# A change to a kernel

A Trainium2 kernel in Tile. Each change is traced through the code before it is run; then its result is given, and at the end why.

## The inputs

From the reference program:

~~~python
kernel_name = 'mk_gnn_ffn_d4_gnn_r16_ae2ca6'
~~~

The reference program's inputs, by name, type and shape:

~~~text
x: float32 [3125, 256]
src: int32 [100000]
dst: int32 [100000]
edge_attr_2: float32 [100000, 2]
edge_attr_3: float32 [100000, 3]
edge_weight: float32 [100000]
L0_gnn_W: float32 [256, 256]
L0_gnn_b: float32 [256]
L0_gnn_W1: float32 [256, 256]
L0_gnn_b1: float32 [256]
L0_gnn_W2: float32 [256, 256]
L0_gnn_b2: float32 [256]
L0_ffn_router_w: float32 [8, 256]
L0_ffn_w1: float32 [8, 256, 256]
L0_ffn_b1: float32 [8, 256]
L0_ffn_w2: float32 [8, 256, 256]
L0_ffn_b2: float32 [8, 256]
L1_gnn_W_forward: float32 [64, 256]
L1_gnn_W_reverse: float32 [64, 256]
L1_gnn_attn_forward: float32 [1, 4, 64]
L1_ffn_Wr: float32 [256, 8]
L1_ffn_br: float32 [8]
L1_ffn_ln_g: float32 [8, 256]
L1_ffn_ln_b: float32 [8, 256]
L1_ffn_W1: float32 [8, 256, 1024]
L1_ffn_b1: float32 [8, 1024]
L1_ffn_W2: float32 [8, 1024, 256]
L1_ffn_b2: float32 [8, 256]
L2_gnn_W: float32 [256, 256]
L2_gnn_a_src: float32 [8, 32]
L2_gnn_a_dst: float32 [8, 32]
L2_gnn_edge_W: float32 [256, 3]
L2_gnn_edge_b: float32 [256]
L2_gnn_bias: float32 [256]
L2_ffn_Wg: float32 [8, 256]
L2_ffn_bg: float32 [8]
L2_ffn_W1: float32 [8, 1024, 256]
L2_ffn_b1: float32 [8, 1024]
L2_ffn_W2: float32 [8, 256, 1024]
L2_ffn_b2: float32 [8, 256]
L3_gnn_W: float32 [3, 256, 256]
L3_gnn_b: float32 [3, 256]
L3_ffn_gate_w: float32 [256, 8]
L3_ffn_gate_b: float32 [8]
L3_ffn_w1: float32 [8, 256, 1024]
L3_ffn_b1: float32 [8, 1024]
L3_ffn_w2: float32 [8, 1024, 256]
L3_ffn_b2: float32 [8, 256]
~~~

## The kernel

This version passes the check below. Parts that the changes do not touch are left out, as marked.

~~~python
import math
from contextlib import ExitStack, contextmanager
import concourse.bass as bass
import concourse.tile as tile
from concourse import mybir
from concourse._compat import with_exitstack
from concourse.bass import ds
from concourse import bass_isa
F32 = mybir.dt.float32
BF16 = mybir.dt.bfloat16
F32R = mybir.dt.float32r
I32 = mybir.dt.int32
AF = mybir.ActivationFunctionType
OP = mybir.AluOpType
AX = mybir.AxisListType
PE = mybir.EngineType.PE
SP = mybir.EngineType.SP
DVE = mybir.EngineType.DVE
ACT = mybir.EngineType.Activation
PSUM = bass.MemoryType.PSUM
DRAM = bass.MemoryType.DRAM
P = 128
N = 3125
NT = 25
LAST = N - (NT - 1) * P
D = 256
NE = 8
E = 100000
EP = 125
EC = 800
TP = 80
TC = E // TP
CH = 4
G = CH * P
NU = (E + NT * (G - 1)) // G
NCK = NU * CH
# ... lines 37 to 42 left out
NKB = (E // P + NBLK + NT * (CH - 1)) // CH * CH
# ... lines 44 to 49 left out
ER = 100
# ... lines 51 to 56 left out
GT = 256
# ... lines 58 to 64 left out
class Net:
    def __init__(self, ctx, tc, a, out):
        self.ctx, self.tc, self.nc, self.a, self.out = ctx, tc, tc.nc, a, out
        self.const = ctx.enter_context(tc.tile_pool(name="const", bufs=1))
        self.dram = ctx.enter_context(tc.tile_pool(name="dram", bufs=1, space=DRAM))
        self.small = ctx.enter_context(tc.tile_pool(name="small", bufs=2))
        self.n_loads = 0
    def constants(self):
        nc, const = self.nc, self.const
# ... lines 74 to 81 left out
        self.identb = const.tile([P, P], BF16, name="identb")
        nc.vector.tensor_copy(self.identb, self.ident)
        self.before = const.tile([P, P], F32, name="before")
        nc.vector.tensor_scalar(self.before, jmp, 0.0, None, op0=OP.is_gt)
# ... lines 86 to 107 left out
        nc.vector.tensor_scalar(out, in_, add, at_least, op0=OP.add, op1=OP.max)
        nc.scalar.activation(out, out, AF.Sqrt)
        nc.vector.reciprocal(out, out)
    def layernorm(self, src, dst, after=None):
# ... lines 112 to 117 left out
        for t0 in range(0, NT, 5):
            for t in range(t0, t0 + 5):
                st = self.small.tile([P, 6], F32, name="ln_st", bufs=4)
# ... lines 121 to 134 left out
    def transposed(self, src, dst, psum, n=NT):
# ... lines 136 to 147 left out
    def normal(self, prep, at, scale=None):
        nc, src = self.nc, self.x
# ... lines 150 to 152 left out
        def stats(t):
            if prep is not None:
                prep(t)
            st = self.small.tile([P, 6], F32, name="ln_st", bufs=4)
# ... lines 157 to 172 left out
        def row(t, out):
            nc.scalar.activation(out, src[:, t, :], AF.Identity, scale=rstd[:, t : t + 1],
                                 bias=far[:, t : t + 1])
        return [(at, stats), (at + 1, root), (at + 2, inverse)], at + 7, row, mv, rstd
    def front(self, pool, xn, psum, prep, each, first=None, then=()):
        nc = self.nc
        stages, at, norm, mv, rstd = self.normal(prep, 0 if first is None else 1)
        if first is not None:
            stages.append((0, first))
        rows, pts, xTs = {}, {}, {}
        def normed(t):
            rows[t] = pool.tile([P, D], F32, name="ln_x", bufs=3) if xn is None else xn[:, t, :]
            norm(t, rows[t])
        def turned(t):
            pts[t] = psum.tile([P, 2, P], F32, name="ps_tr", bufs=2)
            row = rows.pop(t)
            for k in range(2):
                nc.tensor.transpose(pts[t][:, k, :], row[:, k * P : (k + 1) * P], self.ident)
# ... lines 191 to 199 left out
    def split(self, pool, src, parts, name):
        nc = self.nc
        nc.vector.tensor_copy(parts[0], src)
        rest = pool.tile(list(src.shape), F32, name=name)
        nc.vector.tensor_tensor(rest, src, parts[0], op=OP.subtract)
        nc.vector.tensor_copy(parts[1], rest)
        nc.vector.tensor_tensor(rest, rest, parts[1], op=OP.subtract)
        nc.vector.tensor_copy(parts[2], rest)
    def one_hots(self, pool, name, out, of, n, bufs=2):
# ... lines 209 to 219 left out
    def in_order(self, *engines):
        traced = self.nc.cur_bb.bb.instructions
        before = traced[-1] if len(traced) else None
        yield
        start = next((i + 1 for i in reversed(range(len(traced))) if traced[i] is before), 0)
        last = {}
        for ins in list(traced[start:]):
            if ins.engine not in engines or isinstance(ins, mybir.InstTensorLoad):
                continue
            if ins.engine in last:
                self.tc.add_manual_dep(
                    ins, last[ins.engine].name,
                    mybir.DependencyInfo(mybir.DependencyClass.NoSync, mybir.DependencyReason.DATA),
                    reason="in the order written")
            last[ins.engine] = ins
    def load_regs(self, engine, of, u, n, after, most=NT - 1):
# ... lines 236 to 242 left out
    def load_reg(self, engine, u, after, of=None, most=NT - 1):
        return self.load_regs(engine, self.tid if of is None else of, u, 1, after, most)[0]
# ... lines 245 to 248 left out
    def sort_edges(self):
        nc, tc, a = self.nc, self.tc, self.a
        self.tables = self.dram.tile([2 * (E + G), 8], F32, name="sorted_d")
        with tc.tile_pool(name="sg", bufs=1) as keep:
            with tc.tile_pool(name="sd", bufs=1) as pool:
                self.x = self.const.tile([P, NT, D], F32, name="x")
                rows = [self.x.rearrange("p t d -> p (t d)")[:ER, i * EC // ER * EP : (i + 1) * EC // ER * EP]
                        .rearrange("p (r e) -> p r e", e=EP) for i in range(5)]
                self.rank_constants(pool)
                with tc.tile_pool(name="sl", bufs=1) as lp, \
                        tc.tile_pool(name="sd_ps", bufs=1, space=PSUM) as psum:
                    wrong = self.out_of_order(lp, psum, rows)
                self.blank_chunks(pool)
                v = nc.values_load(wrong[0:1, 0:1], min_val=0, max_val=E)
                with tc.If(v > 0):
                    self.table_of_edges(1)
                    self.sort_by_dst(self.tables[E + G :])
# ... lines 266 to 285 stand in the diff
        nc, tc, a = self.nc, self.tc, self.a
        table = self.tables[part * (E + G) : (part + 1) * (E + G)]
        def flat(name, w=1):
            return bass.AP(tensor=a[name].tensor, offset=a[name].offset, ap=[[TC * w, TP], [1, TC * w]])
        with tc.tile_pool(name="te", bufs=1) as pool:
            pay = pool.tile([TP, TC, 8], F32, name="pay_d")
            at = pool.tile([TP, TC, 3], F32, name="at")
            nc.sync.dma_start(out=at.rearrange("p c w -> p (c w)"), in_=flat("edge_attr_3", 3))
            nc.scalar.copy(pay[:, :, 0:3], at)
            at2 = pool.tile([TP, TC, 2], F32, name="at2")
            nc.sync.dma_start(out=at2.rearrange("p c w -> p (c w)"), in_=flat("edge_attr_2", 2))
            nc.scalar.copy(pay[:, :, 6:8], at2)
            for i, name in ((3, "edge_weight"), (4, "src"), (5, "dst")):
                k = pool.tile([TP, TC], F32 if i == 3 else I32, name=name)
                nc.sync.dma_start(out=k, in_=flat(name))
                nc.scalar.copy(pay[:, :, i], k)
            nc.sync.dma_start(out=table[:E].rearrange("(p c) w -> p c w", p=TP), in_=pay)
            pad = pool.tile([P, CH, 8], F32, name="pad")
            nc.vector.memset(pad, 0.0)
            nc.sync.dma_start(out=table[E:].rearrange("(p c) w -> p c w", p=P), in_=pad)
    def out_of_order(self, pool, psum, rows):
        nc, a = self.nc, self.a
        NR = EC // ER
# ... lines 309 to 313 left out
        d = a["dst"]
# ... lines 315 to 320 left out
        src = pool.tile([ER, NR, EP], I32, name="srcs")
        nc.sync.dma_start(out=src, in_=flat("src"))
        nc.scalar.dma_start(out=rows[2], in_=flat("edge_weight"))
        at = pool.tile([ER, NR, EP, 2], F32, name="rows_at")
# ... lines 325 to 331 left out
        wrong = self.const.tile([P, 1], I32, name="wrong")
        nc.vector.tensor_copy(wrong, ps)
        nc.scalar.copy(rows[0], key[:, :, :EP])
        nc.vector.tensor_copy(rows[1], src)
        for i in range(2):
            nc.gpsimd.tensor_copy(rows[3 + i], at[:, :, :, i])
        return wrong
    def rows_of_table(self, pool, table, rows):
        nc = self.nc
        NR = EC // ER
        with self.tc.tile_pool(name="rt", bufs=1) as pool:
            part = pool.tile([ER, NR, EP * 8], F32, name="rt_rows")
            nc.sync.dma_start(out=part, in_=table[:E].rearrange("(r q e) w -> q r (e w)", q=ER, e=EP))
            of = part.rearrange("q r (e w) -> q r e w", w=8)
            for i, k in enumerate((5, 4, 3, 6, 7)):
                nc.vector.tensor_copy(rows[i], of[:, :, :, k])
    def blank_chunks(self, pool):
        nc = self.nc
        self.chunks = self.dram.tile([P * NKB, 5], F32, name="chunks")
# ... lines 351 to 357 left out
    def sort_by_dst(self, table):
        nc, tc = self.nc, self.tc
        B = 16
        tabs = [table] + [self.dram.tile([E, 8], F32, name=f"radix{i}") for i in range(3)]
        with tc.tile_pool(name="rx", bufs=1) as pool, tc.tile_pool(name="rx_ps", bufs=1, space=PSUM) as psum:
            one = pool.tile([EP, EC], F32, name="rx_one")
            nc.vector.memset(one, 1.0)
            for i in range(3):
                pay = pool.tile([EP, EC, 8], F32, name="rx_pay")
                nc.sync.dma_start(out=pay, in_=tabs[i][:E].rearrange("(p c) w -> p c w", p=EP))
                ki = pool.tile([EP, EC], I32, name="rx_key")
                nc.vector.tensor_copy(ki, pay[:, :, 5])
                di = pool.tile([EP, EC], I32, name="rx_digit")
                nc.vector.tensor_scalar(di, ki, 4 * i, B - 1, op0=OP.arith_shift_right, op1=OP.bitwise_and)
                dg = pool.tile([EP, EC], F32, name="rx_df")
                nc.vector.tensor_copy(dg, di)
# ... lines 374 to 376 left out
                for b in range(B):
                    m = pool.tile([EP, EC], F32, name="rx_m", bufs=2)
                    nc.vector.tensor_scalar(m, dg, float(b), None, op0=OP.is_equal)
# ... lines 380 to 392 left out
                nc.vector.tensor_tensor(first, first, tot, op=OP.subtract)
                nc.vector.tensor_tensor(first[:EP], first[:EP], ps[:EP], op=OP.add)
                for b in range(B):
                    m = pool.tile([EP, EC], F32, name="rx_m", bufs=2)
                    nc.vector.tensor_scalar(m, dg, float(b), first[:EP, b : b + 1], op0=OP.is_equal, op1=OP.mult)
                    nc.vector.tensor_tensor(rank, rank, m, op=OP.add)
                row = pool.tile([EP, EC], I32, name="rx_row")
                nc.vector.tensor_copy(row, rank)
                to = tabs[i + 1]
                for c in range(EC):
                    sc = nc.gpsimd.indirect_dma_start(
                        out=to, out_offset=bass.IndirectOffsetOnAxis(ap=row[:, c : c + 1], axis=0),
                        in_=pay[:, c, :], in_offset=None)
# ... lines 406 to 412 stand in the diff
        ps = psum.tile([P, NT], F32, name="ps_tot")
        nc.tensor.matmul(ps, self.ones[:NT], dn, start=True, stop=True)
        n = pool.tile([P, NT], F32, name="gd_n")
        nc.vector.tensor_copy(n, ps)
        gi = pool.tile([P, NT], I32, name="groups_i")
        nc.vector.tensor_scalar(gi, ps, float(G - 1), None, op0=OP.add)
        gj = pool.tile([P, NT], I32, name="groups_j")
        nc.vector.tensor_scalar(gj, gi, G.bit_length() - 1, None, op0=OP.arith_shift_right)
        groups = pool.tile([P, NT], F32, name="groups")
        nc.vector.tensor_scalar(groups, gj, 1.0, None, op0=OP.max)
        start = pool.tile([P, NT], F32, name="start")
        nc.vector.tensor_tensor_scan(start, self.ones[:, :NT], groups, 0.0, OP.mult, OP.add)
        self.n_groups = const.tile([1, 1], I32, name="n_groups")
        nc.vector.tensor_copy(self.n_groups, start[0:1, NT - 1 :])
        nc.vector.tensor_tensor(start, start, groups, op=OP.subtract)
        short = pool.tile([P, NT], F32, name="gd_short")
        nc.vector.scalar_tensor_tensor(short, groups, -float(G), n, op0=OP.mult, op1=OP.add)
        iu = self.ki[:, :NU]
        tf = pool.tile([P, NU], F32, name="gd_tf")
        nc.vector.memset(tf, 0.0)
        es = pool.tile([P, NU], F32, name="gd_es")
        nc.vector.tensor_scalar(es, iu, float(G), None, op0=OP.mult)
        end = pool.tile([P, NU], F32, name="gd_end")
        nc.vector.tensor_copy(end, n[:, 0:1].to_broadcast([P, NU]))
        for b in range(1, NT):
            at = pool.tile([P, NU], F32, name="gd_at", bufs=2)
            nc.vector.tensor_scalar(at, iu, start[:, b : b + 1], None, op0=OP.is_ge)
            nc.vector.tensor_tensor(tf, tf, at, op=OP.add)
            nc.vector.scalar_tensor_tensor(es, at, short[:, b - 1 : b], es, op0=OP.mult, op1=OP.add)
            nc.vector.scalar_tensor_tensor(end, at, n[:, b : b + 1], end, op0=OP.mult, op1=OP.add)
        nc.vector.tensor_scalar(es, es, float(E), None, op0=OP.min)
        self.tid_d = const.tile([1, NU], I32, name="tid_d")
        nc.vector.tensor_copy(self.tid_d, tf[0:1])
        self.goes_d = const.tile([P, NU + 1], F32, name="goes_d")
        nc.vector.memset(self.goes_d, 0.0)
        nc.vector.tensor_tensor(self.goes_d[:, 1:NU], tf[:, 1:], tf[:, : NU - 1], op=OP.is_equal)
        over = pool.tile([1, NU], F32, name="gd_over")
# ... lines 450 to 452 left out
        self.to_d = const.tile([1, NU], I32, name="to_d")
        nc.vector.tensor_tensor(self.to_d, over, tf[0:1], op=OP.add)
        other = pool.tile([1, 1], F32, name="gd_other")
# ... lines 456 to 480 stand in the diff
        j = pool.tile([P, CH], F32, name="gd_j")
        nc.vector.tensor_scalar(j, self.pidx.to_broadcast([P, CH]), float(CH), None, op0=OP.mult)
        nc.vector.tensor_tensor(j, j, self.iota[:, :CH], op=OP.add)
        nc.vector.tensor_tensor(rawg[:, :, :, 3], j[:, None, :].to_broadcast([P, NU, CH]),
                                end[:, :, None].to_broadcast([P, NU, CH]), op=OP.is_lt)
        code = pool.tile([P, NU, CH], F32, name="gd_code")
        iub = iu1[:, :, None].to_broadcast([P, NU, CH])
        nc.vector.tensor_tensor(code, rawg[:, :, :, 5], iub, op=OP.add)
        nc.vector.tensor_tensor(code, code, rawg[:, :, :, 3], op=OP.mult)
        nc.vector.tensor_tensor(code, code, iub, op=OP.subtract)
        self.codes = self.dram.tile([NUP * G + 2], F32, name="codes")
        more = (NUP - NU) * CH
        ends = pool.tile([P, more], F32, name="gd_ends")
        nc.vector.memset(ends, -1e6)
        nc.sync.dma_start(out=self.codes[0:1].rearrange("(a b) -> a b", a=1), in_=ends[0:1, 0:1])
        nc.sync.dma_start(out=self.codes[NU * G + 1 : NUP * G + 1].rearrange("(p b) -> p b", p=P), in_=ends)
        nc.sync.dma_start(out=self.codes[NUP * G + 1 :].rearrange("(a b) -> a b", a=1), in_=ends[0:1, 0:1])
        nc.sync.dma_start(out=self.codes[1 : NU * G + 1].rearrange("(u p c) -> p u c", p=P, c=CH), in_=code)
        di = pool.tile([P, NCK], I32, name="tb_ri")
        nc.vector.tensor_copy(di, raw[:, :, 5])
        dj = pool.tile([P, NCK], I32, name="tb_i")
        nc.vector.tensor_scalar(dj, di, P - 1, None, op0=OP.bitwise_and)
        lo = const.tile([P, NCK], F32, name="lo_d")
        nc.vector.tensor_copy(lo, dj)
        nc.vector.scalar_tensor_tensor(lo, lo, 1.0, raw[:, :, 3], op0=OP.add, op1=OP.mult)
        nc.vector.tensor_scalar(lo, lo, 1.0, None, op0=OP.subtract)
        self.lo_d = lo
    def edge_rows(self, pool):
        nc = self.nc
        self.lo_rows = self.dram.tile([NCK, P], BF16, name="lo_rows")
        lo_b = pool.tile([P, NCK], BF16, name="er_lo")
        nc.vector.tensor_copy(lo_b, self.lo_d)
        self.att_rows = self.dram.tile([NCK * 9, P], BF16, name="att_rows")
        parts = pool.tile([P, NU, 9, CH], BF16, name="er_parts")
        att = self.raw_g[:, :, 0:3].rearrange("p (u c) a -> p u a c", c=CH)
        self.split(pool, att, [parts[:, :, 3 * i : 3 * i + 3, :] for i in range(3)], "tb_cnt")
        pf = parts.rearrange("p u r c -> p (u r c)")
        self.er_all = self.dram.tile([P, NCK * 10], BF16, name="er_all")
        nc.sync.dma_start(out=self.er_all[:, :NCK], in_=lo_b)
        nc.sync.dma_start(out=self.er_all[:, NCK:], in_=pf)
    def penalties(self, pool):
        nc = self.nc
        NH = NUP // 2
        self.pens = self.dram.tile([NUP * 2, LP], F32, name="pens")
        co = pool.tile([NH, 2, G + 2], F32, name="pn_co")
        for i in range(2):
            nc.sync.dma_start(out=co[:, i], in_=bass.AP(
                tensor=self.codes.tensor, offset=self.codes.offset + i * NH * G, ap=[[G, NH], [1, G + 2]]))
        pen = pool.tile([NH, 2, 2, LP], F32, name="pn_pen")
        nc.vector.memset(pen, 0.0)
        for s in range(2):
            c = co[:, :, s * GH : s * GH + GH + 2]
            nc.vector.tensor_tensor(pen[:, :, s, : GH + 1], c[:, :, : GH + 1], c[:, :, 1:], op=OP.is_equal)
            nc.vector.tensor_tensor(pen[:, :, s, GH + 1 : GH + 3], c[:, :, 0:2], c[:, :, GH:], op=OP.is_equal)
        nc.vector.tensor_scalar(pen, pen, 1.0, BIG, op0=OP.subtract, op1=OP.mult)
        for i in range(2):
            for j in range(2):
                for q in range(4):
                    at = self.pens.offset + (i * NH * 2 + 4 * q + 2 * j) * LP
                    nc.sync.dma_start(
                        out=bass.AP(tensor=self.pens.tensor, offset=at, ap=[[2 * SB * LP, NH // SB], [1, 2 * LP]]),
# ... lines 542 to 558 stand in the diff
        nc = self.nc
        NS = len(UPTO)
        R = 3 * 32
# ... lines 562 to 571 left out
        for r in range(3):
            nc.vector.tensor_copy(df[:, r, :NT], self.ident[:, :NT])
            nc.vector.tensor_tensor(df[:, r, 1:NT], df[:, r, 1:NT], self.ident[:, : NT - 1], op=OP.subtract)
# ... lines 575 to 577 left out
        nc.vector.tensor_scalar(q5, self.iota[:EP, :NT], float(J5), self.pidx[:EP], op0=OP.mult, op1=OP.subtract)
# ... lines 579 to 586 left out
        same = pool.tile([EP, J5], F32, name="rk_same")
# ... lines 588 to 607 left out
        edges = pool.tile([NT, NS], F32, name="rk_edges")
        for i, u in enumerate(UPTO):
            nc.vector.memset(edges[:, i : i + 1], float(EP * u))
        half = pool.tile([P, NT], F32, name="rk_half")
        nc.vector.tensor_scalar(half, self.iota[:, :NT], -1.0, 0.5, op0=OP.mult, op1=OP.add)
        self.rank_const = rep, dif, same, halfg, halfn, byte, beforeb, c125, edges, half, zb
    def ranks(self, keep, rows):
        nc, tc, const = self.nc, self.tc, self.const
        NS = len(UPTO)
        R = 3 * 32
        J5 = 5
        rep, dif, same, halfg, halfn, byte, beforeb, c125, edges, half, zb = self.rank_const
# ... lines 620 to 622 left out
        row = keep.tile([EP, EC], I32, name="tb_row")
        self.pay, self.row, self.hi, self.lo = pay, row, hi, lo
        self.ki = keep.tile([P, NKB], F32, name="bk_k")
        nc.gpsimd.iota(self.ki, pattern=[[1, NKB]], base=0, channel_multiplier=0,
                       allow_small_or_imprecise_dtypes=True)
        with ExitStack() as st:
            mp = st.enter_context(tc.tile_pool(name="rk", bufs=1))
# ... lines 630 to 633 left out
            with tc.tile_pool(name="rk_tp", bufs=2, space=PSUM) as psum:
                H = EC // 2
                for i in (0, 1):
                    for h in range(2):
                        pt = psum.tile([EP, H], F32, name="rk_pt")
                        for q in range(4):
                            nc.tensor.transpose(pt[:, q * ER : (q + 1) * ER], rows[i][:, 4 * h + q, :],
                                                self.ident[:ER, :ER])
                        nc.vector.tensor_copy(ints[i][:, h * H : (h + 1) * H], pt)
# ... lines 643 to 647 left out
            psum = st.enter_context(tc.tile_pool(name="rk_ps", bufs=1, space=PSUM))
            sp = tc.tile_pool(name="rs", bufs=1)
# ... lines 650 to 657 left out
            if True:
# ... lines 659 to 679 left out
                mp = st.enter_context(tc.tile_pool(name="re", bufs=1))
                pn = psum.tile([NT, 2, NT], F32, name="rk_n")
# ... lines 682 to 746 left out
                last = mp.tile([NT, 1], F32, name="rk_last")
# ... lines 748 to 793 left out
                for i in (2, 3, 4):
                    for h in range(2):
                        pt = psum.tile([EP, H], F32, name="rk_pf", bufs=2)
# ... lines 797 to 817 left out
    def degrees(self, pool, psum):
# ... lines 819 to 837 left out
        for c0 in range(0, EC, JB):
# ... lines 839 to 855 left out
        pt = pool.tile([P, 2 * NT], F32, name="deg_sums")
# ... lines 857 to 877 left out
    def places_of_blocks(self, pool, psum, goes_on, to_i):
# ... lines 879 to 886 left out
        ki = self.ki
# ... lines 888 to 891 left out
        for h in range(4):
# ... lines 893 to 903 left out
            end = pool.tile([P, N2], F32, name="bk_end", bufs=2)
# ... lines 905 to 912 left out
        self.tiles = self.dram.tile([1, NKB + NKB // CH], I32, name="tiles")
# ... lines 914 to 919 left out
    def blocks(self):
        nc, tc = self.nc, self.tc
        SP = mybir.EngineType.SP
        self.mats = self.dram.tile([NBLK + 1, P, 2, P], F32, name="mats")
        with tc.tile_pool(name="bk", bufs=1) as pool, ExitStack() as st, \
# ... lines 925 to 929 left out
            with tc.tile_pool(name="bt", bufs=1) as tp:
# ... lines 931 to 934 left out
            last = []
            NS = len(UPTO)
# ... lines 937 to 948 left out
            def build(parts, between):
# ... lines 950 to 983 left out
                def products(k):
                    c0 = k % 4
# ... lines 986 to 994 left out
                def sums(k, ps):
                    for i in range(2):
# ... lines 997 to 1000 left out
                        if (k + i) % 4 == 0:
                            regs[:] = self.load_regs(SP, to_i, k, 4, last[-8] if len(last) >= 8 else None, NBLK)
# ... lines 1003 to 1007 left out
                        last.append(o)
# ... lines 1009 to 1016 left out
                with self.in_order(PE, DVE, ACT, SP):
# ... lines 1018 to 1042 left out
            with ExitStack() as more:
                for k0, k1 in TAILS:
                    more.enter_context(tc.If(n > k0))
                    build([(k0, k1)], lambda i: None)
    def first_layer(self, xp, psum):
        nc, a = self.nc, self.a
        self.xw = self.dram.tile([P, NT, D], F32, name="xw")
        w = xp.tile([P, 2, D], F32, name="w", bufs=1)
        nc.scalar.dma_start(out=w, in_=a["L0_gnn_W"].rearrange("(k p) f -> p k f", p=P))
        norm = self.layernorm(self.x, None, self.ranked)
        for t in range(NT):
            xn = xp.tile([P, D], F32, name="xn")
            norm(t, xn)
            ps = psum.tile([P, 2, P], F32, name="ps_tr")
            for k in range(2):
                nc.tensor.transpose(ps[:, k, :], xn[:, k * P : (k + 1) * P], self.ident)
            xT = xp.tile([P, 2, P], F32, name="xT")
            self.copy(t, xT, ps)
            py = psum.tile([P, D], F32, name="ps_y")
            for k in range(2):
                nc.tensor.matmul(py, xT[:, k, :], w[:, k, :], start=k == 0, stop=k == 1)
            y = xp.tile([P, D], F32, name="y0")
            self.copy(t + 1, y, py)
            nc.scalar.dma_start(out=self.xw[:, t, :], in_=y)
    def gcn_inputs(self):
        nc, tc, a = self.nc, self.tc, self.a
        self.l0 = ExitStack()
        loads = []
        if True:
            keep = self.l0.enter_context(tc.tile_pool(name="l0", bufs=1, side="right"))
# ... lines 1073 to 1082 left out
                     nc.vector.tensor_tensor(self.x, self.x, b2[:, None, :].to_broadcast([P, NT, D]), op=OP.add)]
            self.first_inputs = w1, bc, y
            self.before_build = {SP: loads, DVE: ready}
# ... lines 1086 to 1091 stand in the diff
            w2 = gp.tile([P, 2, D], F32, name="w2")
# ... lines 1093 to 1099 stand in the diff
                    of = self.mats[:NBLK].rearrange("(i j) p m n -> j m p i n", j=NT)[t, 1]
                    for i in range(0, NT, NT if t else 5):
                        i1 = i + (NT if t else 5)
                        (nc.scalar if i == 5 or i == 15 else nc.sync).dma_start(out=m[:, i:i1], in_=of[:, i:i1])
# ... lines 1104 to 1113 stand in the diff
                    ps = psum.tile([P, 2, P], F32, name="ps_tr")
                    for k in range(2):
                        nc.tensor.transpose(ps[:, k, :], acc[:, k * P : (k + 1) * P], self.ident)
                        nc.vector.tensor_scalar(hT[:, k, t * P : (t + 1) * P], ps[:, k, :],
                                                bc[:, 0, k : k + 1], None, op0=OP.add)
                for n0 in range(0, NT * P, 512):
                    n1 = min(n0 + 512, NT * P)
                    for f in range(2):
                        ps = psum.tile([P, 512], F32, name="ps_h")
# ... lines 1123 to 1127 left out
            self.l0.close()
            outs = st.enter_context(tc.tile_pool(name="l0ops", bufs=2, space=PSUM))
# ... lines 1130 to 1158 left out
    def softmax8(self, pool, lg):
# ... lines 1160 to 1163 left out
        nc.vector.tensor_tensor(p, lg, m[:, :, None].to_broadcast([P, NT, NE]), op=OP.subtract)
# ... lines 1165 to 1182 left out
    def top2(self, pool, p):
        nc = self.nc
        m1, oh1, _ = self.top(pool, p, "t1")
        p2 = pool.tile([P, NT, NE], F32, name="t_rest")
        nc.vector.scalar_tensor_tensor(p2, oh1, -3e38, p, op0=OP.mult, op1=OP.add)
        m2, oh2, _ = self.top(pool, p2, "t2")
# ... lines 1189 to 1200 left out
    def pair_of_scores(self, pool, lg):
        nc = self.nc
        m1, oh1, m2, oh2 = self.top2(pool, lg)
        nc.vector.tensor_tensor(m2, m2, m1, op=OP.subtract)
# ... lines 1205 to 1209 left out
    def slots(self, pool, keep, psum, oh1, oh2, numbers):
# ... lines 1211 to 1218 left out
        pn = psum.tile([P, NT, NE], F32, name="ps_n", bufs=1)
# ... lines 1220 to 1235 left out
        row = pool.tile([P, NT, NE], F32, name="sl_row")
# ... lines 1237 to 1240 left out
        slot = pool.tile([P, 2, NT], F32, name="sl_s")
# ... lines 1242 to 1267 left out
        tiles = pool.tile([P, P], BF16, name="sl_tiles")
        self.nc.scalar.copy(tiles, self.iota)
        return values, tiles
    def members(self, pool, keep, psum, slot, n, numbers):
        nc = self.nc
        k = slot.shape[1]
        values, tiles = numbers
        J = n * GT // P
# ... lines 1276 to 1284 left out
        pt = psum.tile([P, 3, J], F32, name="ps_tok", bufs=1)
# ... lines 1286 to 1311 left out
    def experts(self, eid, tok, to, xrows, ybuf, pre, b, F, act, usual, scale_shift=None, gated=False,
                between=None):
        nc, a = self.nc, self.a
        SP = mybir.EngineType.SP
        FP = F // P
        per = 1 if gated else 2
        with ExitStack() as st:
            tc = self.tc
            wp = st.enter_context(tc.tile_pool(name="ew", bufs=3))
            hp = st.enter_context(tc.tile_pool(name="eh", bufs=2))
# ... lines 1322 to 1324 left out
            last = []
            def group(u):
# ... lines 1327 to 1338 left out
                    h = wp.tile([P, 2], F32, name="es")
                    last[-1] = nc.sync.dma_start(
                        out=h, in_=scale_shift[1][:, ds(r, 1), :].rearrange("p o k -> p (o k)"))
                xb = hp.tile([P, GJ, D + gated], F32, name="xb", bufs=3)
                for j in range(GJ):
                    self.gather(xb[:, j, :], xrows, tok[:, GJ * u + j : GJ * u + j + 1])
                xe = hp.tile([P, 2, GT], F32, name="xe")
                for k in range(2):
                    pt = psum.tile([P, GT], F32, name="ps_tr")
                    for j in range(GJ):
                        nc.tensor.transpose(pt[:, j * P : (j + 1) * P], xb[:, j, k * P : (k + 1) * P], self.ident)
                    if scale_shift is None:
                        self.copy(k, xe[:, k, :], pt)
                    else:
                        nc.vector.tensor_scalar(xe[:, k, :], pt, g[:, k : k + 1], h[:, k : k + 1],
                                                op0=OP.mult, op1=OP.add)
                hT = hp.tile([P, FP, GT], F32, name="hT")
                for f in range(FP):
                    ps = psum.tile([P, GT], F32, name="ps_h", bufs=3)
# ... lines 1358 to 1361 left out
                yb = hp.tile([P, GJ, D], F32, name="yb", bufs=3)
                for j in range(GJ):
# ... lines 1364 to 1368 left out
                    if gated:
                        nc.vector.tensor_scalar(yb[:, j, :], yb[:, j, :], xb[:, j, D:], None, op0=OP.mult)
                        self.finite(hp, yb[:, j, :])
                for j in range(GJ):
# ... lines 1373 to 1376 left out
                    tc.declare_no_dep(sc.ins, group=f"outputs{pre}", reason="rows of other tokens")
# ... lines 1378 to 1383 left out
            with ExitStack() as more:
                for u0, u1 in zip(usual, usual[1:]):
                    more.enter_context(tc.If(n > u0))
                    last.clear()
                    for u in range(u0, u1):
                        group(u)
    def expert_buffers(self, pool):
        nc = self.nc
        zero = pool.tile([P, D], F32, name="slot_zero")
        nc.vector.memset(zero, 0.0)
        self.xrows = [self.dram.tile([NT * P, D], F32, name=f"xrows{i}") for i in range(3)]
        self.ybuf = [self.dram.tile([2 * NT * P, D], F32, name=f"ybuf{i}") for i in range(3)]
        self.xgated = self.dram.tile([NT * P, D + 1], F32, name="xgated")
        self.ygated = self.dram.tile([NT * P, D], F32, name="ygated")
        for t in range(0, NT, 5):
            nc.scalar.dma_start(out=self.ygated.rearrange("(t p) d -> p t d", p=P)[:, t : t + 5, :],
                                in_=zero[:, None, :].to_broadcast([P, 5, D]))
        for yb in self.ybuf:
            for i in range(2):
                nc.scalar.dma_start(out=yb[((i + 1) * NT - 1) * P + LAST : (i + 1) * NT * P],
                                    in_=zero[: P - LAST])
    def routed(self, layer, prep, first=None):
        nc, tc, a = self.nc, self.tc, self.a
        st = ExitStack()
        xp = st.enter_context(tc.tile_pool(name="ex", bufs=1, side="right"))
        with tc.tile_pool(name="exn", bufs=1) as np_, \
                tc.tile_pool(name="exps", bufs=2, space=PSUM) as psum:
            xn = (np_ if layer else xp).tile([P, NT, D], F32, name="xn")
# ... lines 1412 to 1416 left out
            m1, oh1, m2, oh2 = (self.pair_of_scores if layer == 2 else self.pair_of_probs)(xp, lg)
# ... lines 1418 to 1427 left out
            tok, to, eid = self.slots(np_, xp, psum, oh1, oh2, numbers)
        self.chosen = st, xn, m1, m2, tok, to, eid
    def moe(self, layer, then):
        nc, tc, a = self.nc, self.tc, self.a
# ... lines 1432 to 1442 stand in the diff
        else:
            self.experts(eid, tok, to, xrows, ybuf, "L2_ffn_W", "L2_ffn_b", 1024, AF.Relu, USUAL_NG)
        yp = st.enter_context(tc.tile_pool(name="ey", bufs=3, side="right"))
        of = ybuf.rearrange("(i t p) d -> p i t d", i=2, p=P)
# ... lines 1447 to 1456 left out
        then(prep, st)
    def attention(self, prep, before):
# ... lines 1459 to 1462 left out
        stash = self.dram.tile([NKB // CH, P, CH * TW], F32, name="stash")
        rows = self.dram.tile([NKB, P], BF16, name="src_rows")
        QS = 4
        with ExitStack() as st:
            keep = st.enter_context(tc.tile_pool(name="l1", bufs=1))
# ... lines 1468 to 1473 left out
            with tc.tile_pool(name="l1x", bufs=1) as xp, \
                    tc.tile_pool(name="l1t", bufs=4) as tp, \
                    tc.tile_pool(name="l1xps", bufs=2, space=PSUM) as psum:
                ch = xp.tile([P, NKB, 5], F32, name="ch")
                nc.sync.dma_start(out=ch, in_=self.chunks.rearrange("(p c) w -> p c w", p=P))
                for k0 in range(0, NKB, P):
                    n = min(P, NKB - k0)
                    pt = psum.tile([P, P], F32, name="ps_r")
                    nc.tensor.transpose(pt[:n], ch[:, k0 : k0 + n, 0], self.ident)
                    row = tp.tile([P, P], BF16, name="row")
                    nc.scalar.copy(row[:n], pt[:n])
                    nc.scalar.dma_start(out=rows[k0 : k0 + n], in_=row[:n])
                nc.scalar.copy(lo, ch[:, :, 1])
                nc.scalar.copy(ab, ch[:, :, 3:5])
                w = xp.tile([P, 2, 2 * TW], F32, name="w")
# ... lines 1489 to 1491 left out
                at = xp.tile([O, H], F32, name="at")
                nc.sync.dma_start(out=at, in_=a["L1_gnn_attn_T"])
                for i, name in enumerate(("L1_gnn_W_forward", "L1_gnn_W_reverse")):
                    wr = xp.tile([O, D], F32, name="wr", bufs=2)
# ... lines 1496 to 1509 left out
                self.front(xp, None, psum, prep, each, then=(kept,))
            before.close()
            late = st.enter_context(tc.tile_pool(name="l1e", bufs=1))
# ... lines 1513 to 1517 left out
            def settle(k0, k1, i):
                e = ex[:, k0:k1, :]
                nc.vector.scalar_tensor_tensor(e, e, 0.2, e, op0=OP.mult, op1=OP.max)
                no = late.tile([P, NKB - USUAL_NKB], F32, name="none")
# ... lines 1522 to 1528 stand in the diff
                    for i, (k0, k1) in parts.items():
                        done[k1 // CH - 1] = (k0, k1, i)
                    ohs, gs, regs, last = {}, {}, {}, {}
                    for q in range(q0, q1 + 2):
                        if q < q1:
                            lb = gp.tile([P, G], BF16, name="lb")
                            nc.sync.dma_start(out=lb, in_=row_bcast(rows, G, q * G))
                            oh = mp.tile([P, G], F32, name="ot")
                            nc.vector.tensor_scalar(oh, lb, self.pidx, None, op0=OP.is_equal)
                            ohs[q] = oh
                            regs[q] = self.load_regs(PE, src_tile, q * CH, CH, last.get(q - 3))
                        if q0 <= q - 1 < q1:
                            oh = ohs.pop(q - 1)
                            ps = psum.tile([P, CH, 256], F32, name="ps_g")
                            for c, r in enumerate(regs.pop(q - 1)):
                                last[q - 1] = nc.tensor.matmul(
# ... lines 1545 to 1547 left out
                        if q0 <= q - 2 < q1:
# ... lines 1549 to 1553 left out
                                                    op=OP.mult)
                            m = mp.tile([P, CH, TW], F32, name="m")
                            nc.gpsimd.tensor_tensor(m, f[:, :, 0, :], f[:, :, 1, :], op=OP.add)
                            nc.scalar.copy(ex[:, k : k + CH, :], m[:, :, O:])
# ... lines 1558 to 1563 stand in the diff
                with tc.If(n > USUAL_NKB):
                    messages(USUAL_NKB // CH, NKB // CH, {QS: (USUAL_NKB, NKB)})
            best = self.small.tile([P, H], F32, name="l1_best")
            most = self.small.tile([P, H], F32, name="l1_most")
# ... lines 1568 to 1573 left out
            flat = acc.rearrange("p t d -> p (t d)")
            with tc.tile_pool(name="l1s", bufs=4) as sp, tc.tile_pool(name="l1w", bufs=1) as wp, \
                    tc.tile_pool(name="l1ps", bufs=4, space=PSUM) as psum:
# ... lines 1577 to 1586 stand in the diff
                            oh = sp.tile([P, CH, P], F32, name="oh")
                            if q % 3 == 2:
                                ab1 = sp.tile([P, CH, P], F32, name="oh_abs", bufs=2)
# ... lines 1590 to 1607 left out
                        if q0 <= q - 2 < q1:
                            r = self.load_reg(DVE, q - 2, adds[-4] if len(adds) >= 4 else None, dst_tile)
                            sl = flat[:, ds(r * AW, AW)]
                            adds.append(nc.vector.tensor_tensor(sl, sl, pss.pop(q - 2), op=OP.add))
# ... lines 1612 to 1617 stand in the diff
                    sums(USUAL_NKB // CH, NKB // CH)
            rec = self.small.tile([P, NT, H], F32, name="l1_rec")
            nc.vector.tensor_scalar(rec, acc[:, :, H * O : H * O + H], 1e-10, None, op0=OP.add)
            nc.vector.reciprocal(rec, rec)
            self.in_norm = self.const.tile([P, NT], F32, name="in_norm")
# ... lines 1623 to 1628 left out
    def gat_constants(self, pool, psum):
        nc = self.nc
        H, R = 8, P
# ... lines 1632 to 1650 left out
        of = pool.tile([P, 1], F32, name="c_of")
        nc.vector.scalar_tensor_tensor(of, group, 2.0, bits[1], op0=OP.mult, op1=OP.add)
# ... lines 1653 to 1660 left out
        nc.vector.tensor_tensor(self.halves[:, 0, :], self.halves[:, 0, :], self.halves[:, 1, :], op=OP.subtract)
# ... lines 1662 to 1671 left out
        pt = psum.tile([H, R], F32, name="c_pt")
        nc.tensor.transpose(pt, self.of_head, self.ident[:R, :R])
        self.to_rows = pool.tile([H, R], F32, name="c_to_rows")
        nc.vector.tensor_copy(self.to_rows, pt)
    def gat(self, prep, before):
# ... lines 1677 to 1681 left out
        R = P
        SP = mybir.EngineType.SP
        self.tid = self.tid_d
        idx, lo = self.idx_d, self.lo_d
        table = self.dram.tile([NT * P, TW], F32, name="table2")
        rows = self.dram.tile([NT * P, 2, D], F32, name="rows2")
        kept = self.dram.tile([P, NT, D], F32, name="kept")
        with ExitStack() as st:
            keep = st.enter_context(tc.tile_pool(name="l2", bufs=1))
# ... lines 1691 to 1705 left out
            with tc.tile_pool(name="l2x", bufs=1) as xp, \
                    tc.tile_pool(name="l2t", bufs=3) as tp, \
                    tc.tile_pool(name="l2xps", bufs=2, space=PSUM) as psum:
# ... lines 1709 to 1740 left out
            with tc.tile_pool(name="l2g", bufs=1) as gp, tc.tile_pool(name="l2i", bufs=3) as ip, \
# ... lines 1742 to 1783 left out
                    at = ip.tile([27, G], BF16, name="at")
# ... lines 1785 to 1798 left out
                def encode(k):
                    at = ins[k][2]
                    ersk[k] = []
                    for h in range(2):
                        er = op.tile([P, G], F32, name="er", bufs=4)
# ... lines 1804 to 1890 left out
                def back(b):
                    al, pen, _ = part[b]
# ... lines 1893 to 1945 left out
                        same = bp.tile([H, 1], F32, name="same")
# ... lines 1947 to 2084 left out
    def hops(self, prep, before):
        nc, tc, a = self.nc, self.tc, self.a
        with ExitStack() as st:
            keep = st.enter_context(tc.tile_pool(name="l3h", bufs=1))
# ... lines 2089 to 2093 left out
            stages, at, norm, _, _ = self.normal(prep, 0, self.out_norm)
            rows = {}
            def row(t):
                rows[t] = keep.tile([P, D], F32, name="hn", bufs=4)
# ... lines 2098 to 2109 left out
    def hops_with(self, parts, w, b, of):
        nc, tc = self.nc, self.tc
        with ExitStack() as st:
            keep = st.enter_context(tc.tile_pool(name="l3", bufs=1))
            gp = st.enter_context(tc.tile_pool(name="l3g", bufs=3))
            op = st.enter_context(tc.tile_pool(name="l3o", bufs=3))
            psum = st.enter_context(tc.tile_pool(name="l3ps", bufs=2, space=PSUM))
            def rows():
# ... lines 2118 to 2133 left out
            for i in range(3):
# ... lines 2135 to 2160 left out
                def turned(t):
                    acc = state[t]
                    pt = psum.tile([P, 2, P], F32, name="ps_tr")
# ... lines 2164 to 2192 left out
    def switch(self):
        nc, tc, a = self.nc, self.tc, self.a
        with ExitStack() as st:
            xp = st.enter_context(tc.tile_pool(name="s", bufs=1))
            self.finite_constants(xp)
            with tc.tile_pool(name="sx", bufs=1) as np_, \
# ... lines 2199 to 2205 left out
                prb, oh, _ = self.top(np_, p, "t1")
# ... lines 2207 to 2215 left out
                pn = psum.tile([P, NT, NE], F32, name="ps_n", bufs=1)
# ... lines 2217 to 2243 left out
                of = np_.tile([P, NT, NE], F32, name="of")
# ... lines 2245 to 2307 left out
    same = ["L0_gnn_W", "L0_gnn_W1", "L0_gnn_W2", "L0_gnn_b2", "L0_ffn_w1", "L0_ffn_w2", "L0_ffn_b2",
            "L1_gnn_W_forward", "L1_gnn_W_reverse", "L1_ffn_Wr", "L1_ffn_br", "L1_ffn_W1", "L1_ffn_W2",
            "L1_ffn_b2", "L2_gnn_edge_b", "L2_gnn_bias", "L2_ffn_bg", "L2_ffn_b2", "L3_gnn_W", "L3_gnn_b",
            "L3_ffn_gate_w", "L3_ffn_gate_b", "L3_ffn_w1", "L3_ffn_w2", "L3_ffn_b2", "L2_gnn_a_src",
            "L2_gnn_a_dst"]
# ... lines 2313 to 2343 left out
~~~

## The check

Each version is built for the chip and then run in the instruction-level simulator with its race detector on. The run must end, and the outputs must be finite and agree with the reference within bounds. A version can fail by a data race, a semaphore race, a deadlock, NaN or inf, wrong values, a read of memory that it has not written, or a refusal by the build. The simulator fills memory that was never written with NaN and refuses most reads of bytes that still belong to an earlier tile. Tile gives a tile its slot at its first write; tiles of one tag take their slots in the order in which the code first writes them, while other ready work may be reordered; a deadlock over slots is found when the kernel is built. The race detector takes semaphore waits and drains, with what follows from them, as order. Queue order serves between TensorE's matmuls and transposes, except in the row-tile case below; on another engine it does not order a compute instruction's write after an earlier compute instruction's read, whatever the distance. It also counts as data races, when nothing orders them, two engines on one PSUM bank and 32-partition quadrant, reads included; two matmuls from different row tiles of one tiling mode into one bank and quadrant; and two Pool instructions in which different Q7 cores both read or both write the same 16 partitions, the cores being counted from each operand's start partition. A wait on an engine's compute instruction covers its earlier compute instructions. Most reads of SBUF or PSUM bytes last written under another tensor's name are refused, padding included.

## Change 1, to the kernel above

~~~diff
--- before.py
+++ after.py
@@ -266,20 +266,16 @@
                     self.rows_of_table(pool, self.tables[E + G :], rows)
                 self.ranks(keep, rows)
             self.load_x()
-            with tc.tile_pool(name="sr", bufs=1) as early:
-                with tc.tile_pool(name="st", bufs=1) as gpool, \
-                        tc.tile_pool(name="st_ps", bufs=1, space=PSUM) as psum, \
-                        tc.tile_pool(name="l0x", bufs=2) as xp, tc.tile_pool(name="l0xps", bufs=2, space=PSUM) as xpsum:
-                    starts = self.groups_of_dst(early, gpool, psum, wrong)
-                    self.first_layer(xp, xpsum)
-                    self.table_of_edges(0)
-                    self.load_groups(early, starts)
-                with tc.tile_pool(name="dg", bufs=1) as pool, \
-                        tc.tile_pool(name="dg_ps", bufs=1, space=PSUM) as psum:
-                    self.expert_buffers(pool)
-                    self.degrees(pool, psum)
-                    self.codes_of_groups(pool)
-                    self.edge_rows(pool)
+            with tc.tile_pool(name="st", bufs=1) as gpool, \
+                    tc.tile_pool(name="st_ps", bufs=1, space=PSUM) as psum, \
+                    tc.tile_pool(name="l0x", bufs=2) as xp, tc.tile_pool(name="l0xps", bufs=2, space=PSUM) as xpsum:
+                self.groups_of_dst(gpool, psum, wrong)
+                self.first_layer(xp, xpsum)
+                self.table_of_edges(0)
+            with tc.tile_pool(name="dg", bufs=1) as pool, \
+                    tc.tile_pool(name="dg_ps", bufs=1, space=PSUM) as psum:
+                self.expert_buffers(pool)
+                self.degrees(pool, psum)
             self.gcn_inputs()
             self.blocks()
     def table_of_edges(self, part):
@@ -406,7 +402,7 @@
                     tc.declare_no_dep(sc.ins, group=f"radix{i}", reason="rows of other edges")
                     tc.add_to_no_dep_group(f"radix{i}", sc.ins)
         nc.sync.dma_start(out=table[:E], in_=tabs[3])
-    def groups_of_dst(self, early, pool, psum, wrong):
+    def groups_of_dst(self, pool, psum, wrong):
         nc, const = self.nc, self.const
         dn = pool.tile([NT, NT], F32, name="gd_dn")
         nc.vector.tensor_scalar(dn, self.ident[:NT, :NT], self.sizes, None, op0=OP.mult)
@@ -456,25 +452,28 @@
         nc.vector.tensor_scalar(other, wrong[0:1], 0.0, float(E + G), op0=OP.is_gt, op1=OP.mult)
         es_i = const.tile([1, NU], I32, name="es_d")
         nc.vector.tensor_scalar(es_i, es[0:1], other, None, op0=OP.add)
-        left = early.tile([P, NU], F32, name="gd_left")
+        left = pool.tile([P, NU], F32, name="gd_left")
         nc.vector.tensor_tensor(left, end, es, op=OP.subtract)
-        iu1 = early.tile([P, NU], F32, name="gd_iu1")
-        nc.vector.tensor_scalar(iu1, iu, 1.0, None, op0=OP.add)
-        self.left, self.iu1 = left, iu1
-        return es_i
-    def load_groups(self, early, es_i):
+        self.left = self.dram.tile([P, NU], F32, name="left_d")
+        nc.sync.dma_start(out=self.left, in_=left)
+        self.starts = es_i
+    def load_groups(self, pool):
         nc = self.nc
         SP = mybir.EngineType.SP
-        raw = early.tile([P, NCK, 8], F32, name="raw_d")
-        rawg = raw.rearrange("p (u c) w -> p u c w", c=CH)
+        self.raw_g = pool.tile([P, NCK, 8], F32, name="raw_d")
+        rawg = self.raw_g.rearrange("p (u c) w -> p u c w", c=CH)
         last = []
         for u in range(NU):
-            r = self.load_reg(SP, u, last[u - 8] if u >= 8 else None, es_i, 2 * E + G)
+            r = self.load_reg(SP, u, last[u - 8] if u >= 8 else None, self.starts, 2 * E + G)
             last.append(nc.sync.dma_start(
                 out=rawg[:, u], in_=self.tables[ds(r, G), :].rearrange("(p c) w -> p c w", c=CH)))
-        self.raw_g = raw
+            yield
     def codes_of_groups(self, pool):
-        nc, const, raw, end, iu1 = self.nc, self.const, self.raw_g, self.left, self.iu1
+        nc, const, raw = self.nc, self.const, self.raw_g
+        end = pool.tile([P, NU], F32, name="gd_left")
+        nc.sync.dma_start(out=end, in_=self.left)
+        iu1 = pool.tile([P, NU], F32, name="gd_iu1")
+        nc.vector.tensor_scalar(iu1, self.ki[:, :NU], 1.0, None, op0=OP.add)
         rawg = raw.rearrange("p (u c) w -> p u c w", c=CH)
         self.idx_d = const.tile([P, NCK], I32, name="idx_d")
         nc.vector.tensor_copy(self.idx_d, raw[:, :, 4])
@@ -542,17 +541,17 @@
                         in_=pen[4 * j + q :: SB, i].rearrange("u s w -> u (s w)"))
     def rows_of_edges(self, pool, psum):
         nc = self.nc
-        er = pool.tile([P, NCK * 10], BF16, name="er")
-        nc.scalar.dma_start(out=er, in_=self.er_all)
         i = 0
-        for src, dst, n in ((er[:, :NCK], self.lo_rows, NCK), (er[:, NCK:], self.att_rows, NCK * 9)):
+        for src, dst, n in ((self.er_all[:, :NCK], self.lo_rows, NCK), (self.er_all[:, NCK:], self.att_rows, NCK * 9)):
             for c0 in range(0, n, P):
                 m = min(P, n - c0)
-                pt = psum.tile([P, P], BF16, name="ps_h")
-                nc.tensor.transpose(pt[:m], src[:, c0 : c0 + m], self.identb)
+                er = pool.tile([P, P], BF16, name="er", bufs=4)
+                nc.sync.dma_start(out=er[:, :m], in_=src[:, c0 : c0 + m])
+                pt = psum.tile([P, P], BF16, name="ps_h", bufs=2)
+                nc.tensor.transpose(pt[:m], er[:, :m], self.identb)
                 row = pool.tile([P, P], BF16, name="er_row", bufs=4)
                 self.copy(i, row[:m], pt[:m])
-                nc.scalar.dma_start(out=dst[c0 : c0 + m], in_=row[:m])
+                nc.sync.dma_start(out=dst[c0 : c0 + m], in_=row[:m])
                 i += 1
                 yield
     def rank_constants(self, pool):
@@ -1086,6 +1085,8 @@
     def gcn(self):
         nc, tc, a = self.nc, self.tc, self.a
         w1, bc, y = self.first_inputs
+        self.edges = ExitStack()
+        groups = self.load_groups(self.edges.enter_context(tc.tile_pool(name="sr", bufs=1)))
         with ExitStack() as st:
             gp = st.enter_context(tc.tile_pool(name="l0g", bufs=1))
             gT = gp.tile([P, 2, NT * P], F32, name="hT")
@@ -1093,7 +1094,6 @@
             nc.scalar.dma_start(out=w2, in_=a["L0_gnn_W2"].rearrange("(k p) f -> p k f", p=P))
             with tc.tile_pool(name="l0h", bufs=1) as hp, \
                     tc.tile_pool(name="l0hps", bufs=2, space=PSUM) as psum:
-                rows = self.rows_of_edges(hp, psum)
                 hT = hp.tile([P, 2, NT * P], F32, name="h7T")
                 for t in range(NT):
                     m = hp.tile([P, NT, P], F32, name="m", bufs=3)
@@ -1104,10 +1104,8 @@
                     pa = psum.tile([P, D], F32, name="ps_a")
                     for i in range(NT):
                         nc.tensor.matmul(pa, m[:, i, :], y[:, i, :], start=i == 0, stop=i == NT - 1)
-                    for _ in range(3):
-                        next(rows, None)
-                    if t == 2:
-                        self.penalties(hp)
+                    for _ in range(NU // NT + 1):
+                        next(groups, None)
                     acc = hp.tile([P, D], F32, name="acc", bufs=2)
                     nc.vector.tensor_tensor(acc, pa, y[:, t, :], op=OP.add)
                     nc.vector.tensor_scalar(acc, acc, self.dinv[:, t : t + 1], None, op0=OP.mult)
@@ -1432,11 +1430,17 @@
         st, xn, m1, m2, tok, to, eid = self.chosen
         xrows, ybuf = self.xrows[layer], self.ybuf[layer]
         if layer == 0:
+            cp = self.edges.enter_context(tc.tile_pool(name="cg", bufs=1))
             def between(u):
+                if u == 1:
+                    self.codes_of_groups(cp)
+                if u == 3:
+                    self.edge_rows(cp)
                 if u < 5:
                     part = self.x[:, 5 * u : 5 * u + 5, :]
                     nc.vector.tensor_tensor(part, part, xn[:, 5 * u : 5 * u + 5, :], op=OP.add)
             self.experts(eid, tok, to, xrows, ybuf, "L0_ffn_w", "L0_ffn_b", 256, AF.Gelu, USUAL_NG, between=between)
+            self.edges.close()
         elif layer == 1:
             self.experts(eid, tok, to, xrows, ybuf, "L1_ffn_W", "L1_ffn_b", 1024, AF.Gelu, USUAL_NG,
                          (a["L1_ffn_ln_g"], a["L1_ffn_ln_b"]))
@@ -1522,7 +1526,8 @@
                 nc.vector.tensor_scalar(no[:, : k1 - k0], lo[:, k0:k1], 0.0, -BIG, op0=OP.is_lt, op1=OP.mult)
                 nc.vector.tensor_tensor(e, e, no[:, : k1 - k0, None].to_broadcast([P, k1 - k0, H]), op=OP.add)
                 nc.vector.tensor_reduce(top[:, i, :], e.rearrange("p c h -> p h c"), AX.X, OP.max)
-            with tc.tile_pool(name="l1g", bufs=6) as gp, tc.tile_pool(name="l1m", bufs=4) as mp, \
+            with tc.tile_pool(name="pn", bufs=1) as pp, \
+                    tc.tile_pool(name="l1g", bufs=6) as gp, tc.tile_pool(name="l1m", bufs=4) as mp, \
                     tc.tile_pool(name="l1gps", bufs=4, space=PSUM) as psum:
                 def messages(q0, q1, parts):
                     done = {}
@@ -1558,6 +1563,7 @@
                             nc.sync.dma_start(out=stash[q - 2], in_=m)
                             if q - 2 in done:
                                 settle(*done[q - 2])
+                self.penalties(pp)
                 part = USUAL_NKB // QS
                 messages(0, USUAL_NKB // CH, {i: (i * part, (i + 1) * part) for i in range(QS)})
                 n = nc.values_load(self.n_chunks_i[0:1, 0:1], min_val=0, max_val=NKB)
@@ -1577,10 +1583,13 @@
                 rhss = [wp.tile([P, CH, AW], F32, name=f"rhs{i}") for i in range(4)]
                 for t in rhss:
                     nc.gpsimd.memset(t[:, :, AW - 1 :], 1.0)
+                rows = self.rows_of_edges(sp, psum)
                 def sums(q0, q1):
                     adds, pss = [], {}
                     for q in range(q0, q1 + 2):
                         k = q * CH
+                        if q % 3 == 0:
+                            next(rows, None)
                         if q < q1:
                             m = sp.tile([P, CH, TW], F32, name="ms", bufs=6)
                             nc.sync.dma_start(out=m, in_=stash[q])
@@ -1612,6 +1621,8 @@
                 exps(0, 64)
                 exps(64, USUAL_NKB)
                 sums(0, USUAL_NKB // CH)
+                for _ in rows:
+                    pass
                 n = nc.values_load(self.n_chunks_i[0:1, 0:1], min_val=0, max_val=NKB)
                 with tc.If(n > USUAL_NKB):
                     exps(USUAL_NKB, NKB)
~~~

### Trace

1. The hunks, in the diff's order.
- `sort_edges`: pool `sr` goes. `load_groups`, `codes_of_groups` and `edge_rows` leave the function. `groups_of_dst` loses `early`.
- `groups_of_dst`: `gd_left` moves to pool `st` and is stored to DRAM `left_d`. `iu1` is dropped. `self.starts` holds the const tile `es_d`.
- `load_groups`: a generator over `raw_d` [128, NCK, 8] F32, one yield per u.
- `codes_of_groups`: reloads `gd_left`, and builds `gd_iu1` from `self.ki[:, :NU]`.
- `rows_of_edges`: one [P, P] BF16 tile `er` per block, bufs=4, loaded from `er_all`; `ps_h` takes bufs=2; the stores move to nc.sync.
- `gcn`: `self.edges` opens `sr`; 220//25+1 = 9 groups are pulled per t; rows and penalties go.
- `moe` layer 0: pool `cg`, codes at u == 1, edge_rows at u == 3, then `self.edges.close()`.
- `attention`: pool `pn`, penalties before messages; rows pulled at q % 3 == 0 and drained after `sums`.

2. Sizes. G = 4*128 = 512. NU = (100000 + 25*511)//512 = 112775//512 = 220. NCK = 880. `raw_d` takes 880*32 = 28160 bytes per partition. The old `er` took 8800*2 = 17600 bytes, and `pn_co` took 2*514*4 = 4112, so `gcn` grows little once `pn_pen` is counted too. `cg` holds `er_parts` 880*9*2 = 15840, the split remainder 880*3*4 = 10560, `gd_code`, `tb_ri` and `tb_i` at 3520 each, and `er_lo` at 1760. Layer 0 has F = 256, so its weights are small. No overflow can be formed from the printed lines.

3. Are all groups loaded? Trip t=0 pulls u=0..8, t=12 pulls 108..116, and t=24 would pull 216..224. The generator ends after u=219, and `next(groups, None)` absorbs the rest. All 220 DMAs are traced in `gcn`. The index `self.starts` is in `const`, written in `groups_of_dst`. The table is `self.tables`, DRAM pool. `last[u - 8]` is a list inside the generator. This part holds.

4. Is `left_d` written before it is read? `nc.sync.dma_start(out=self.left, in_=left)` writes a `self.dram` tile, and `nc.sync.dma_start(out=end, in_=self.left)` reads it later. Tile tracks the dependence and adds the semaphore. `gd_left` in `st` is released after its store. `codes_of_groups` then reads `end` and `raw`, both in pools still open. Closed by Tile's own tracking.

5. Who owns `self.ki`? Its creation is `self.ki = keep.tile([P, NKB], F32, name="bk_k")` in `ranks(self, keep, rows)`. The argument `keep` comes from `with tc.tile_pool(name="sg", bufs=1) as keep:` in `sort_edges`. `self.blocks()` is the last call within that `with`, and pool `sg` ends there. In the version before, every printed use fell inside: `iu = self.ki[:, :NU]` in `groups_of_dst`, `iu1` beside it, and `ki = self.ki` in `places_of_blocks`. The added line `nc.vector.tensor_scalar(iu1, self.ki[:, :NU], 1.0, None, op0=OP.add)` runs in `moe` for layer 0, at u == 1 of the experts. `gcn` has run by then. No printed line writes `self.ki` again or copies it to `const`.

6. Does anything take those bytes in between? `sr` opens in `gcn` on the default side, the side `sg` has just given back, and `l0g` and `l0h` follow. `sr` takes 28160 bytes, `hT` and `h7T` 25600 each, and the three `m` slots 38400, about 118 KB from the point where `sg` started. `keep` tiles such as `tb_row` (800*4 = 3200) lie there with `bk_k`. Its exact offset rests on left-out lines (620 to 622), yet 118 KB covers any likely place.

7. What does Tile make of that late accessor? A release of a tile depends on all of its accessors, and a tile takes its slot at its first write. The release of `bk_k` therefore includes the `gd_iu1` instruction. A tile of `sr`, `l0g` or `l0h` laid over `bk_k` needs that release before its first write. The `gd_iu1` instruction needs a slot in `cg`, which opens above `sr` over bytes that `l0g` and `l0h` held. Those must be released first, which needs `gcn`'s matmuls and transposes, which need the tiles laid over `bk_k`. The chain closes: `gcn` tile -> release of `bk_k` -> `gd_iu1` -> slot in `cg` -> release of `gcn` tiles. The scheduler can place none of them, and a deadlock over slots is found at the build.

8. Could it end otherwise? If the release were fixed at the pool's exit and ignored later accessors, the read at u == 1 would find bytes written under another name, such as `raw_d` or `hT`, and the simulator would refuse it. The Trainium skill does not say which. A builder check on a closed pool's tile is possible too. None of these is a pass.

9. `rows_of_edges` in `sums`: NCK/128 gives 7 blocks, and NCK*9 = 7920 gives 62, so 69 in all. The loop `for _ in rows: pass` would drain whatever the q % 3 pulls left over. Each `er` is written in columns :m by its DMA and read in `er[:, :m]`. The last block of 880 has m = 112, and `pt[:m]` and `row[:m]` match. The PE transpose writes a BF16 `pt`, and an even count of 128 lands cleanly, as the Trainium skill's PSUM page states. Ordering is by Tile's semaphores.

10. PSUM in `l1ps`: the pool default is bufs=4, and `ps_h` adds 2 banks. With one other tag that makes 6 of 8. The tags of lines 1590 to 1607 are left out, so nothing is claimed.

11. `penalties(pp)` in `attention` reads `self.codes`, a DRAM tile written in `moe` layer 0, before `messages`. Its memset of `pen` covers the pad. DRAM tiles outlive the pools. No fault shows.

12. Weighing: the generators, the DRAM round trips and the drains hold. The read of `self.ki` after `sg` has closed is certain on every schedule. By the release rule it should show first as a slot deadlock at the build. The refused read of overwritten bytes is the next candidate, and a builder refusal is third.

Verdict before the run: it deadlocks (chance of passing: 6 in 100).

### Result

The version deadlocked.

~~~text
DeadlockException: Deadlock detected!
Tile ps_h_44566 (needed by I-44567, InstMatmult from kernel.py::1122) is waiting for a slot of tag 'ps_h' (without tag= or offset=, a tile's tag is its name) of pool 'l0hps' (bufs=2); all of that tag's slots are held by ps_h_44558, ps_h_44562.
If the tiles on a line above must be live at the same time, raise bufs= for their tag or give some of them another tag.
  line 2351, in kernel: with _tile.TileContext(nc) as tc:
~~~

## Trying a fix

Steps 5 and 7 found this fault. `ps_h_44566` in `l0hps` waits while `ps_h_44558` and `ps_h_44562` hold both slots; likely their left-out readers write `gT`, which lies over `bk_k`, unreleased until `gd_iu1` is made. `iu1` needs indices not owned by `sg`.

~~~diff
--- before.py
+++ after.py
@@ -474,5 +474,6 @@
         nc.sync.dma_start(out=end, in_=self.left)
         iu1 = pool.tile([P, NU], F32, name="gd_iu1")
-        nc.vector.tensor_scalar(iu1, self.ki[:, :NU], 1.0, None, op0=OP.add)
+        nc.gpsimd.iota(iu1, pattern=[[1, NU]], base=1, channel_multiplier=0,
+                       allow_small_or_imprecise_dtypes=True)
         rawg = raw.rearrange("p (u c) w -> p u c w", c=CH)
         self.idx_d = const.tile([P, NCK], I32, name="idx_d")
~~~

The iota writes 1 to 220 straight into `gd_iu1`, exact in F32 and equal to the `iu1` that `groups_of_dst` made before the change. No printed accessor of `bk_k` is then left after `sg` closes, so `gcn` can take its bytes. No tile is added, so space stays as it was. The remaining risk is a second fault in left-out pool lifetimes; that seems smaller. Chance of passing: 86 in 100.

The patched version passed the check.

The pass confirms that the late read of `self.ki` caused the deadlock: replacing it cured the fault for the check, though the patched version was not run on a chip. The patch adds no order and gives up no part of the change; one Pool iota takes the place of a Vector instruction. The try guessed at left-out lines for `gT` lying over `bk_k`, and the pass does not prove that placement.

## Why change 1 failed

The deciding rule is Tile's: a tile's release depends on all its accessors, including one traced after its pool has closed. The pool is set by `self.ki = keep.tile(...)` in `ranks`, where `keep` is `sg`. Before the change `iu1` was computed in `groups_of_dst`, inside the `with` of `sg`, so no printed reader of `self.ki` outlived that pool.

On a chip. The build stops while the instructions are being ordered, so no program exists and nothing reaches a chip.

The trace in hindsight. The forecast was right. Step 5 decided it and step 7 derived the slot cycle. Step 7 is too wide where it says that the scheduler can place none of the chain's instructions: two `ps_h` tiles already held their slots, so `gcn` had advanced that far. The matmul that needs the third likely reads `h7T`, in which case the transposes and matmuls of the `t` loop that fill the columns it reads had been placed too. The sums recount: 28160 + 2 × 25600 + 38400 = 117760 bytes, 220 groups over 25 trips of nine, 69 blocks in `rows_of_edges`.

Step 6 took the exact place of `bk_k` from unseen lines, and step 7 guessed that `cg` lies over bytes of `l0g` and `l0h`; the runs prove neither placement. The message and the repair together settle step 8's doubt: the late accessor counts, and neither a refused read nor a closed-pool check comes first. The trace did not predict that `ps_h` would be the tag named. The patched version keeps the parts that steps 9, 10 and 11 look at, so its pass settles the PSUM space of step 10 and bears out the other two in the simulator.

To carry over. When a change moves a function to a later phase, list every tile it reaches through `self` and find the pool that made each; an access after that pool has closed can hold back the tile's release and deadlock the tiles that reuse its bytes, with the message naming a distant tag.
